# A change to a kernel

A Trainium2 kernel in raw Bass. Each change is traced through the code before it is run; then its result is given, and at the end why.

## The inputs

The reference program's inputs, by name, type and shape:

~~~text
x: float32 [16, 100, 256]
ctx_768: float32 [16, 361, 192]
mask_BxS_bk0: bool [16, 100]
g_xattn: float32 [2]
g_ffn: float32 [2]
L0_xattn_Wq: float32 [256, 256]
L0_xattn_Wkv: float32 [512, 192]
L0_ffn_gate_w: float32 [256, 8]
L0_ffn_w1: float32 [8, 256, 1024]
L0_ffn_b1: float32 [8, 1024]
L0_ffn_w2: float32 [8, 1024, 256]
L0_ffn_b2: float32 [8, 256]
L1_xattn_w_q: float32 [256, 256]
L1_xattn_b_q: float32 [256]
L1_xattn_w_k: float32 [192, 256]
L1_xattn_b_k: float32 [256]
L1_xattn_w_v: float32 [192, 256]
L1_xattn_b_v: float32 [256]
L1_xattn_w_o: float32 [256, 256]
L1_xattn_b_o: float32 [256]
L1_ffn_w1: float32 [256, 1024]
L1_ffn_b1: float32 [1024]
L1_ffn_w2: float32 [1024, 256]
L1_ffn_b2: float32 [256]
~~~

## The kernel

This version passes the check below. Parts that the changes do not touch are left out, as marked.

~~~python
from contextlib import ExitStack
import concourse.bass as bass
from concourse import mybir
F32 = mybir.dt.float32
BF16 = mybir.dt.bfloat16
U8 = mybir.dt.uint8
U32 = mybir.dt.uint32
ALU = mybir.AluOpType
ACT = mybir.ActivationFunctionType
AX = mybir.AxisListType
B, S, C = 16, 100, 256
SC, CC = 361, 192
NH, D = 16, 16
G = C // 128
# ... lines 15 to 34 left out
FIRST = 4
# ... lines 36 to 38 left out
SEG = 0.25
SEG_ROUND = 1.5 * 2.0 ** 23 * SEG
QUAD = 4
def flamingo_kernel(nc, t, out_dram):
    with ExitStack() as ctx:
        def sb(name, shape, dt=F32):
            return ctx.enter_context(nc.sbuf_tensor(name, shape, dt))
        def sem(name):
            return ctx.enter_context(nc.semaphore(name))
        x = sb("x", [S, B, C])
        mv = sb("mv", [S, B, 2])
        keep = sb("keep", [S, B])
        tg = sb("tg", [128, 4])
        ident = sb("ident", [128, 128])
# ... lines 53 to 58 stand in the diff
        eb1 = sb("eb1", [128, E, FT])
        fb1 = sb("fb1", [128, FT])
        fb2 = sb("fb2", [128, G])
        bq1 = sb("bq1", [128, G])
        bk1 = sb("bk1", [128, G])
        bv1 = sb("bv1", [128, G])
        wq, wk, wv = sb("wq", [128, G, C]), sb("wk", [128, 2, C]), sb("wv", [128, 2, C])
        gate_w = sb("gate_w", [128, G, E])
        CW = CC + LO
        context = sb("context", [128, 2, 3, CW])
        kept = nc.dram_tensor("turned_contexts", (B, 128, 2, SC), F32).ap()
        ctxT = [sb(f"ctxT{p}", [128, 2, SC]) for p in range(2)]
        ctxT.append(context[:].rearrange("p a t c -> p (a t c)")[:, 0:2 * SC].rearrange("p (g k) -> p g k", g=2))
        xn = sb("xn", [S, C])
# ... lines 73 to 89 left out
        o = sb("o", [S, C])
# ... lines 91 to 94 left out
        xe = sb("xe", [S, C])
        xnT_all = sb("xnT_all", [128, G, B, S + 1])
        xg = parts_f[0][0:S, 0:8 * C].rearrange("p (j c) -> p j c", c=C)
        w2 = sb("expert_w2", [128, FT, E, C])
# ... lines 99 to 102 left out
        b2 = probs_all[0:S, :, :, :].rearrange("p a k s -> p (a k s)")[:, 0:E * C].rearrange("p (e c) -> p e c", c=C)
        GROUPS = (slice(0, FIRST), slice(FIRST, B))
        SIZE = (FIRST, B - FIRST)
# ... lines 106 to 117 left out
        def carve(sizes):
# ... lines 119 to 122 left out
            assert at <= FT * E * C
            return pieces
        wq_rows, wkv_rows, mask_f, gates, eb1_rows, fb1_rows, stats0, mask_u8 = carve(
            (G * C, 2 * G * CW, S, 4, 128, 128, B * 6, S))
        wq_rows = wq_rows.rearrange("p (g c) -> p g c", c=C)
# ... lines 128 to 139 left out
        f_w1, f_w2, wo1, bo1, oT, biased, fixed, seg, g0, g1, chord, hidden, sums, y = carve(
            (G * F, FT * C, G * C, C, G * S, C) + 5 * (DEEP * N,) + (RING_H * N, G * N, G * N))
        f_w1 = f_w1.rearrange("p (g n) -> p g n", g=G)
        f_w2 = f_w2.rearrange("p (f c) -> p f c", c=C)
        wo1 = wo1.rearrange("p (g c) -> p g c", c=C)
# ... lines 145 to 151 left out
        rows_ps = ctx.enter_context(nc.psum_tensor("rows_ps", [128, 2, 512], F32))
        a_ps = ctx.enter_context(nc.psum_tensor("a_ps", [128, 2, 512], F32))
        st_ps = ctx.enter_context(nc.psum_tensor("st_ps", [128, 3, 512], F32))
        o_ps = ctx.enter_context(nc.psum_tensor("o_ps", [128, 512], F32))
        h_ps = [rows_ps, st_ps]
        y_ps = st_ps[0:S, 2, 0:C]
        out_sums = [st_ps, a_ps]
        turned = [bank.rearrange("p (j c) -> p j c", c=C) for bank in (st_ps[0:S, 2, :], o_ps[0:S, :])]
# ... lines 160 to 180 left out
        rstd_made = sem("rstd_made")
# ... lines 182 to 191 left out
        qf_made = sem("qf_made")
# ... lines 193 to 198 left out
        k3_made = sem("k3_made")
# ... lines 200 to 212 left out
        oT4_made = sem("oT4_made")
# ... lines 214 to 216 left out
        x_steps = sem("x_steps")
# ... lines 218 to 245 left out
        xo_steps = sem("xo_steps")
# ... lines 247 to 275 left out
        def limit_of(n):
            return B * (n // B) + B
        def filled(n, half):
            ones_again = 1 if n >= B + 1 and n % RING != 1 else 0
            return FILL * (n // RING + 1) + 16 * half * (1 + ones_again)
        def of_head(h, first, width):
            return slice(h * SW + first, h * SW + first + width)
        def by_head(r):
            return stack[r][:, 0:NH * SW].rearrange("p (h w) -> p h w", w=SW)
        def stages(layer, b):
            s = b - B * layer
            return 0 <= s + AHEAD < B, 0 <= s < B, 0 <= s - 1 < B, 0 <= s - 2 < B
        def sent(n):
            return 16 * len([k for k in range(n % RING, n + 1, RING) if k not in QUICK])
        def y_taken(k):
            return 7 * (k // TOP) + 2 * (k % TOP) + 2
# ... lines 292 to 298 stand in the diff
                def load_context(n):
                    p, b = n % 2, n % B
                    whole = t["ctx"][b, 0:2 * KSTEP, :].rearrange("(t p) c -> p t c", p=KSTEP)
                    rest = t["ctx"][b, 2 * KSTEP:SC, :]
                    sp.dma_start(context[:, p, 0:2, 0:CC], whole).then_inc(ctx_in[p], 16)
                    sp.dma_start(context[0:KEYS[2], p, 2, 0:CC], rest).then_inc(ctx_in[p], 16)
                    sp.dma_start(context[:, p, 0:2, CC:CW], whole[:, :, HI:CC]).then_inc(ctx_in[p], 16)
                    sp.dma_start(context[0:KEYS[2], p, 2, CC:CW], rest[:, HI:CC]).then_inc(ctx_in[p], 16)
                def preset_ones(r):
                    sp.dma_start(by_head(r)[SROWS:MROWS, :, S:SW],
                                 oneb[0:MROWS - SROWS, :].unsqueeze(1).to_broadcast([MROWS - SROWS, NH, SC]))\
                        .then_inc(stacked[r][1], 16)
                def fill_stack(n, half):
                    r = n % RING
# ... lines 313 to 317 left out
                def fill(n):
# ... lines 319 to 321 left out
                    sp.wait_ge(k3_made, n + 1)
# ... lines 323 to 346 left out
                def load_w2(b):
                    half, e = b % 2, b // 2
                    rows = slice(half * F // 2, (half + 1) * F // 2)
# ... lines 350 to 368 left out
                for b in range(-AHEAD, B):
                    project, rows, attend, finish = stages(0, b)
# ... lines 371 to 402 left out
                for k in range(W1_RING, CHOICES):
                    if k == TOP * FIRST:
# ... lines 405 to 415 left out
                for b in range(B, 2 * B):
                    project, rows, attend, finish = stages(1, b)
# ... lines 418 to 432 left out
            def _(pool):
# ... lines 434 to 440 left out
                for n in range(LAYERS * B):
                    pool.wait_ge(k2_made, n + 1)
                    if AHEAD <= n < B or n >= B + AHEAD:
                        pool.wait_ge(m_steps, 4 * (n - AHEAD + 1))
                    pool.tensor_tensor(parts[n % 2][:, 5, :, S:SW], krest[:], parts[n % 2][:, 3, :, S:SW], ALU.subtract)\
                        .then_inc(k3_made, 1)
                for k in range(TILES):
                    p = k % DEEP
                    pool.wait_ge(ends_made, 2 * (k + 1))
                    pool.tensor_tensor(g1[p], g1[p], g0[p], ALU.subtract).then_inc(rise_made, 1)
            @block.scalar
            def _(act):
                def root(i):
# ... lines 454 to 459 stand in the diff
                    if n >= 2:
                        act.wait_ge(pv_done, CHUNKS * (n - 1))
                    act.activation(v[n % 2][0:rows, kt, 0:NH * VS].rearrange("p (h w) -> p h w", w=VS)[:, :, 0:D],
                                   st_ps[0:rows, kt, 0:C].rearrange("p (h d) -> p h d", d=D), ACT.Copy)\
                        .then_inc(v_made, 1)
                def read_xnT(n):
                    act.wait_ge(xnT_ps, n + 1)
                    act.activation(xnT[:].rearrange("p g s -> p (g s)"), o_ps[:, 0:G * S], ACT.Copy)\
                        .then_inc(xnT_made, 1)
                def read_early(layer, j):
                    act.activation(xnT_all[:, :, j, :],
                                   o_ps[:, G * S:G * S + G * (S + 1)].rearrange("p (g w) -> p g w", g=G), ACT.Copy)\
                        .then_inc(xe_read, 1)
# ... lines 473 to 497 left out
                def read_sums(n):
                    act.wait_ge(pv_done, CHUNKS * (n + 1))
                    if n >= 1:
                        act.wait_ge(o_turned, n)
                    act.activation(oT4[:], o_ps[:, 0:CHUNKS * S], ACT.Copy).then_inc(oT4_made, 1)
                def max_rows(n):
                    r = n % RING
                    act.wait_ge(mT_ps, n + 1)
                    k = max((k for k in range(n) if k not in QUICK), default=None)
# ... lines 507 to 523 left out
                def exponentials(n, c):
                    if n == B and c == 0:
                        act.wait_ge(xo_steps, 7 * B)
                    if CHUNKS * n + c >= P_BUFS:
                        act.wait_ge(pv_done, CHUNKS * n + c - P_BUFS + 1)
                    for kt, rows in enumerate(KEYS):
                        act.wait_ge(st_made, EXP * n + 3 * c + kt + 1)
                        act.activation(probs[c % P_BUFS][0:rows, kt, :], st_ps[0:rows, kt, 0:CHUNK * S],
                                       ACT.Exp, scale=SCALE).then_inc(exp_done, 1)
# ... lines 533 to 538 left out
                def exp_logits(r):
                    act.wait_ge(top_made, r + 1)
                    act.activation(prob[r][:], logits[r][:], ACT.Exp, bias=top_logit[r][:]).then_inc(prob_made, 1)
                def send_choice(r):
                    at = slice(TOP * GROUPS[r].start, TOP * GROUPS[r].stop)
# ... lines 544 to 547 left out
                def step(layer, b):
                    project, rows, attend, finish = stages(layer, b)
                    n, m, f = b + AHEAD, b - 1, b - 2
                    s = b - B * layer
                    if finish:
                        read_sums(f)
# ... lines 554 to 556 left out
                    if attend and m in QUICK:
                        quick_rows(m, 0)
                        quick_rows(m, 1)
                    elif attend:
# ... lines 561 to 563 left out
                    if 9 <= s < 9 + FIRST:
# ... lines 565 to 567 left out
                    if s == 13 and layer == 0:
                        act.wait_ge(logits_ps, 1)
                        act.activation(logits[0][:], o_ps[0:SIZE[0], 0:E], ACT.Copy).then_inc(logits_read, 1)
                    if project and layer == 0:
                        read_ctxT(n)
                    if attend:
                        exponentials(m, 0)
                    if attend and m in QUICK:
                        quick_rows(m, 2)
                        quick_rows(m, 3)
                    if project:
                        first_k(n)
                    if attend:
                        exponentials(m, 1)
                    if s == 13 and layer == 0:
                        exp_logits(0)
                    if attend:
                        exponentials(m, 2)
                        exponentials(m, 3)
                    if finish and layer == 1:
                        read_oT(f)
                    if project:
# ... lines 590 to 597 stand in the diff
                        batches = slice(FIRST + 4 * slot + 2 * bank, FIRST + 4 * slot + 2 * bank + 2)
                        act.activation(xnT_all[:, :, batches, :],
                                       a_ps[:, bank, 0:2 * G * (S + 1)].rearrange("p (g j w) -> p g j w", g=G, j=2),
                                       ACT.Copy).then_inc(xg_read, 1)
                def gelu(k):
                    act.wait_ge(biased_made, k + 1)
                    act.activation(act_hid[k % TOP], act_hid[k % TOP], ACT.Gelu).then_inc(act_made, 1)
                def load_x(part, batches):
                    act.dma_start(x[:, batches, :], t["x"][batches, :, :].rearrange("b s c -> s b c"))\
                        .then_inc(x_in[part], 16)
                load_x(0, slice(0, SOON))
                root(0)
                act.wait_ge(wq_turned, 4)
                act.activation(wq[:].rearrange("p c (o n) -> p c o n", o=G),
                               rows_ps[:, 0, :].rearrange("p (c o n) -> p c o n", c=G, o=G), ACT.Copy)\
                    .then_inc(weights_made, 1)
                load_x(1, slice(SOON, B))
                act.wait_ge(wkv_turned, 8)
                for i, w in ((0, wk), (1, wv)):
                    act.activation(w[0:HI, 0, :], st_ps[0:HI, 0, i * C:(i + 1) * C], ACT.Copy).then_inc(weights_made, 1)
                    act.activation(w[:, 1, :], st_ps[:, 1, i * C:(i + 1) * C], ACT.Copy).then_inc(weights_made, 1)
                step(0, -2)
                step(0, -1)
                root(1)
                act.wait_ge(small_in, 5 * 16)
# ... lines 623 to 628 stand in the diff
                gelu(1)
                for slot in range(3):
                    read_group(0, slot)
                    gelu(2 + slot)
                exp_logits(1)
                gelu(5)
                send_choice(1)
                for k in range(6, 27):
                    gelu(k)
                root(4)
                gelu(27)
                gelu(28)
                read_xnT(B)
                gelu(29)
                first_k(B)
                second_k(B)
                gelu(30)
                read_xnT(B + 1)
# ... lines 647 to 653 stand in the diff
                    p = k % DEEP
                    act.wait_ge(fixed_made, k + 1)
                    if k >= DEEP:
                        act.wait_ge(offset_made, k - DEEP + 1)
                    act.activation(seg[p], fixed[p], ACT.Identity, bias=round_bias[:]).then_inc(seg_made, 1)
                def segment_ends(k):
                    p = k % DEEP
                    act.wait_ge(seg_made, k + 1)
                    if k >= DEEP:
                        act.wait_ge(chord_made, k - DEEP + 1)
                    for i, g in enumerate((g0, g1)):
                        act.activation(g[p], seg[p], ACT.Gelu, bias=gelu_bias[:, i:i + 1]).then_inc(ends_made, 1)
                def read_sum(q, g):
                    if g == 0:
                        act.wait_ge(half_made, q + 1)
                    else:
                        act.wait_ge(out_made, FT * (q + 1))
                    if q == 0:
                        act.wait_ge(ffn_in, 16 * 3)
                    else:
                        act.wait_ge(y_fixed, G * (q - 1) + g + 1)
                    act.activation(sums[g], out_sums[q % 2][:, g, 0:N], ACT.Identity, bias=fb2[:, g:g + 1])\
# ... lines 676 to 692 stand in the diff
                        read_sum(k // FT - 1, k % FT - LAG)
                for g in range(G):
                    read_sum(QUADS - 1, g)
            @block.tensor
            def _(pe):
                def project_v(n, tiles):
                    for kt in tiles:
                        if n == 0 and kt == 2:
                            pe.wait_ge(biases_made, 2)
                        if n == B:
                            if kt < 2:
                                pe.wait_ge(biased_made, CHOICES)
                            else:
                                pe.wait_ge(xo_steps, y_taken(CHOICES - 1))
# ... lines 707 to 710 left out
                    for kt in tiles:
                        rows = KEYS[kt]
                        pe.matmul(st_ps[0:rows, kt, 0:C], turned_context(n)[:, 0, kt * KSTEP:kt * KSTEP + rows], wv[:, 0, :],
                                  start=True, stop=False)
                    for kt in tiles:
                        rows, half = KEYS[kt], slice(kt % 2 * LO, (kt % 2 + 1) * LO)
                        pe.matmul(st_ps[0:rows, kt, 0:C], turned_context(n)[half, 1, kt * KSTEP:kt * KSTEP + rows],
                                  wv[half, 1, :], start=False, stop=True).then_inc(v_ps, 1)
                def turn_max(n):
                    pe.wait_ge(m_steps, 4 * (n + 1))
                    pe.wait_ge(krest_made, min(n + AHEAD + 1, limit_of(n)))
                    if n >= B + 2:
                        pe.wait_ge(out_read, n - B - 1)
                    if n in QUICK:
# ... lines 725 to 735 left out
                def turn_xn(n, early=None):
                    if n >= 1:
                        pe.wait_ge(qf_made, n)
                        pe.wait_ge(oT4_made, max(base_of(n), n - AHEAD - 1))
                    if n == B:
                        pe.wait_ge(weight_ready, 2)
                    if early is not None:
                        pe.wait_ge(xe_made, early + 1)
                        for g in range(G):
                            last = pe.matmul(o_ps[:, G * S + g * (S + 1):G * S + (g + 1) * (S + 1)],
# ... lines 746 to 748 left out
                    for g in range(G):
                        last = pe.transpose(o_ps[:, g * S:(g + 1) * S], xn[:, g * 128:(g + 1) * 128],
# ... lines 751 to 768 left out
                def project_q(n, early=None):
# ... lines 770 to 772 left out
                    for g in range(G):
                        for c in range(G):
                            last = pe.matmul(o_ps[:, g * S:(g + 1) * S], wq[:, c, g * 128:(g + 1) * 128],
                                             xnT[:, c, :], start=(c == 0), stop=(c == G - 1))
                    last.then_inc(q_ps, 1)
                def project_k(n, part):
# ... lines 779 to 787 left out
                    for g in range(G):
# ... lines 789 to 791 left out
                        else:
                            half = slice(g * LO, (g + 1) * LO)
                            pe.matmul(a_ps[:, g, 0:SC], wk[half, 1, g * 128:(g + 1) * 128], turned_context(n)[half, 1, :],
                                      start=False, stop=True).then_inc(k_ps, 1)
                def turn_sums(n):
                    pe.wait_ge(oT4_made, n + 1)
                    pe.wait_ge(krest_made, min(n + AHEAD + 3, limit_of(n)))
# ... lines 799 to 803 left out
                def turn_o(n):
                    pe.wait_ge(o_made, n + 1)
                    pe.wait_ge(mT_made, min(n + 2, limit_of(n)))
# ... lines 807 to 812 left out
                def project_out(n):
# ... lines 814 to 816 left out
                    for c in range(G):
                        last = pe.matmul(a_ps[0:S, 1, 0:C], oT[:, c, :], wo1[:, c, :],
                                         start=(c == 0), stop=(c == G - 1))
                    last.then_inc(out_ps, 1)
                def row_scores(n, i):
# ... lines 822 to 829 left out
                    for j in range(2):
# ... lines 831 to 833 left out
                        pe.matmul(rows_ps[:, j, 0:SC], stack[r][0:SROWS, of_head(h, 0, 128)],
                                  stack[r][0:SROWS, of_head(h, S, SC)], start=True, stop=True).then_inc(rows_made, 1)
                def scores_T(n, c):
                    r = n % RING
                    if n in QUICK:
                        if c == 1:
                            pe.wait_ge(mT_made, n + 1)
                        else:
                            pe.wait_ge(quick_made, 3 * QUICK.index(n) + max(c, 1))
                    elif c == 0:
                        pe.wait_ge(m_in[r], sent(n))
                        if n == 0:
                            pe.wait_ge(presets, RING + 4)
                    for kt in range(3):
                        width = KEYS[kt] if n in QUICK else 128
                        if c == 0 and n + 1 < limit_of(n):
                            pe.wait_ge(v_made, 3 * (n + 1) + kt + 1)
                        elif EXP * n + 3 * c - 3 + kt >= 0:
                            pe.wait_ge(exp_done, EXP * n + 3 * c - 3 + kt + 1)
                        for j in range(CHUNK):
                            h = ORDER[c * CHUNK + j]
                            last = pe.matmul(st_ps[0:width, kt, j * S:(j + 1) * S],
                                             stack[r][:, of_head(h, S + kt * KSTEP, width)],
                                             stack[r][:, of_head(h, 0, S)], start=True, stop=True)
                        last.then_inc(st_made, 1)
                def weighted_sums(n, c):
                    if c == 0:
                        pe.wait_ge(v_made, 3 * (n + 1))
                        pe.wait_ge(qf_made, min(n + AHEAD + 2, limit_of(n)))
                        if n >= 1:
                            pe.wait_ge(oT4_made, n)
                    for kt, rows in enumerate(KEYS):
                        pe.wait_ge(exp_done, EXP * n + 3 * c + kt + 1)
                        for j in range(CHUNK):
                            at = ORDER[c * CHUNK + j] * VS
                            last = pe.matmul(o_ps[j * VW:(j + 1) * VW, c * S:(c + 1) * S],
# ... lines 870 to 873 left out
                def project_logits(r):
                    batches = GROUPS[r]
                    if r == 0:
                        pe.wait_ge(xnT_made, B)
                        pe.wait_ge(xe_read, FIRST)
                        pe.wait_ge(small_in, 5 * 16)
                    else:
                        pe.wait_ge(xg_read, 2 * 3)
                        pe.wait_ge(oT4_made, B)
                    for g in range(G):
                        last = pe.matmul(o_ps[0:SIZE[r], 0:E], xnT_all[:, g, batches, S], gate_w[:, g, :],
                                         start=(g == 0), stop=(g == G - 1))
                    last.then_inc(logits_ps, 1)
                def spread_weights(r):
                    at = slice(TOP * GROUPS[r].start, TOP * GROUPS[r].stop)
# ... lines 889 to 894 left out
                    else:
                        pe.wait_ge(logits_read, 2)
                        place = o_ps[0:S, at]
                    pe.matmul(place, ones[0:1, 0:S], weight_row[:, at], start=True, stop=True)\
                        .then_inc(spread, 1)
                def first_product(k, halves=(0, 1)):
                    b, j, r = k // TOP, k % TOP, k % W1_RING
                    if 0 in halves:
# ... lines 903 to 909 left out
                        if b >= FIRST:
                            pe.wait_ge(xg_read, 2 * ((b - FIRST) // 4 + 1))
# ... lines 912 to 919 left out
                def second_product(k):
# ... lines 921 to 925 left out
                    else:
                        pe.wait_ge(xo_steps, y_taken(k - 1))
# ... lines 928 to 931 left out
                def turn_group(layer, slot):
                    n = 3 * layer + slot
                    pe.wait_ge(xg_made, 4 * (n + 1))
                    if slot == 0:
# ... lines 936 to 946 left out
                def hidden_tile(k):
# ... lines 948 to 955 left out
                    for g in range(G):
                        last = pe.matmul(rows_ps[:, f % H_BANKS, 0:N], f_w1[:, g, f * 128:(f + 1) * 128],
# ... lines 958 to 986 left out
                def keep_busy(place, count):
                    for i in range(count):
                        pe.matmul(place, ident[:], wq[:, 0, :], start=True, stop=True)
                def step(layer, b):
                    project, rows, attend, finish = stages(layer, b)
                    n, m, f = b + AHEAD, b - 1, b - 2
                    s = b - B * layer
                    early = FIRST * layer + s - 9 if 9 <= s < 9 + FIRST else None
# ... lines 995 to 997 left out
                    if attend:
# ... lines 999 to 1001 left out
                            first_product(0)
                        else:
                            hidden_tile(0)
                    if project:
                        turn_xn(n, early)
                    if rows:
                        project_v(b, (2,))
                        row_scores(b, 1)
                    if s == 13 and layer == 0:
                        project_logits(0)
                    if project:
                        if layer == 0:
                            turn_context(n)
# ... lines 1015 to 1035 stand in the diff
                    if project:
                        project_k(n, 1)
                    if rows:
                        row_scores(b, 4)
                    if attend:
                        scores_T(m, 1)
                        weighted_sums(m, 0)
                    if s == B - 1 and layer == 0:
                        spread_weights(0)
                    if s == 0:
                        pe.wait_ge(v_made, 3 * b + 1)
                        keep_busy(st_ps[:, 0, 0:C], 2)
                    if rows:
                        row_scores(b, 5)
                    if attend:
                        scores_T(m, 2)
                        weighted_sums(m, 1)
                    if s == 0:
                        pe.wait_ge(v_made, 3 * b + 1)
                        keep_busy(st_ps[:, 0, 0:C], 3)
                    if rows:
                        row_scores(b, 6)
                    if attend:
                        scores_T(m, 3)
                    if finish:
                        turn_sums(f)
                    if s == 0:
                        pe.wait_ge(v_made, 3 * b + 1)
                        keep_busy(st_ps[:, 0, 0:C], 3)
                    if rows:
                        row_scores(b, 7)
                    if attend:
# ... lines 1068 to 1070 left out
                    if attend:
# ... lines 1072 to 1076 left out
                pe.transpose(rows_ps[0:S, 1, 0:B], mask_f, ident[0:B, 0:B]).then_inc(mask_turned, 1)
                pe.wait_ge(wq_in, 16)
                for c in range(G):
                    for p in range(G):
                        pe.transpose(rows_ps[:, 0, (c * G + p) * 128:(c * G + p + 1) * 128],
                                     wq_rows[:, p, c * 128:(c + 1) * 128], ident[:]).then_inc(wq_turned, 1)
                pe.wait_ge(wkv_in, 2 * 16)
                for i in range(2 * G):
                    pe.transpose(st_ps[0:HI, 0, i * 128:(i + 1) * 128], wkv_rows[:, i, 0:HI], ident[:])\
                        .then_inc(wkv_turned, 1)
                    pe.transpose(st_ps[:, 1, i * 128:(i + 1) * 128], wkv_rows[:, i, HI:CW], ident[:])\
                        .then_inc(wkv_turned, 1)
                pe.wait_ge(consts, 4)
                pe.wait_ge(weights_made, 5)
                step(0, -2)
                pe.wait_ge(small_in, 5 * 16)
# ... lines 1093 to 1099 stand in the diff
                first_product(1)
                turn_sums(B - 1)
                for k in range(CHOICES):
                    if k == TOP * FIRST:
                        pe.wait_ge(at_in[1], 16)
                    second_product(k)
                    if k == 3:
                        project_logits(1)
                    if k == 28:
                        project_q(B)
                        project_k(B, 0)
                        project_k(B, 1)
                    if k == 30:
                        project_q(B + 1)
# ... lines 1114 to 1126 left out
                for b in range(B, 2 * B + 1):
                    step(1, b)
# ... lines 1129 to 1143 left out
            def _(dve):
                def add_eps(i, made, count):
                    which, batches = ROOTS[i]
                    dve.wait_ge(made, count)
                    dve.tensor_scalar(rstd[which][:, batches], mv[:, batches, 1], EPS, None, ALU.add)\
                        .then_inc(eps_added, 1)
                def invert(i):
                    which, batches = ROOTS[i]
                    dve.wait_ge(rooted, i + 1)
                    dve.reciprocal(rstd[which][:, batches], rstd[which][:, batches]).then_inc(rstd_made, 1)
                def mask_rows(i):
                    batches = ROOTS[i][1]
                    dve.wait_ge(rstd_made, i + 1)
# ... lines 1157 to 1159 left out
                def normalise(n):
                    b = n % B
                    if n >= 1:
                        dve.wait_ge(xnT_ps, n)
                    if n < B:
                        dve.wait_ge(scaled_made, 1 if b < SOON else 2)
                        scale = scaled[:, b:b + 1]
                    else:
                        dve.wait_ge(rstd_made, 5 if b < 12 else 6)
                        scale = rstd[2][:, b:b + 1]
                    dve.tensor_scalar(xn[:], x[:, b, :], mv[:, b, 0:1], scale, ALU.subtract, ALU.mult)\
                        .then_inc(xn_made, 1)
                def normalise_early(layer, j):
                    dve.wait_ge(rstd_made, 3 + 4 * layer)
                    if layer + j >= 1:
                        dve.wait_ge(xe_turned, FIRST * layer + j)
                    dve.tensor_scalar(xe[:], x[:, j, :], mv[:, j, 0:1], rstd[1 + 2 * layer][:, j:j + 1],
# ... lines 1177 to 1183 stand in the diff
                        b = FIRST + 4 * slot + i
                        dve.tensor_scalar(xg[:, 4 * (n % 2) + i, :], x[:, b, :], mv[:, b, 0:1],
                                          rstd[1 + 2 * layer][:, b:b + 1], ALU.subtract, ALU.mult).then_inc(xg_made, 1)
                def q_slot(n, slot):
                    return parts[n % 2][:, slot, :, 0:S]
                def read_q(n):
                    dve.wait_ge(q_ps, n + 1)
                    if n < B:
                        dve.tensor_copy(qf[:].rearrange("p g s -> p (g s)"), o_ps[:, 0:G * S]).then_inc(qf_made, 1)
                    else:
                        if n == B:
                            dve.wait_ge(later_in, 10 * 16)
                        dve.tensor_tensor(qf[:], o_ps[:, 0:G * S].rearrange("p (g s) -> p g s", g=G),
                                          bq1[:].unsqueeze(2).to_broadcast([128, G, S]), ALU.add).then_inc(qf_made, 1)
                def cut_q(n, piece):
                    if piece == 0:
                        dve.wait_ge(qf_made, n + 1)
# ... lines 1201 to 1222 left out
                def rest_of_k(n):
                    dve.wait_ge(k1_made, n + 1)
                    if n >= 1:
                        dve.wait_ge(k2_made, n)
                        dve.wait_ge(k3_made, n)
# ... lines 1228 to 1247 left out
                def read_out(n):
# ... lines 1249 to 1251 left out
                    dve.tensor_tensor(biased, a_ps[0:S, 1, 0:C], bo1, ALU.add).then_inc(out_read, 1)
                def add_to_x(n, piece):
                    layer, b = layer_of(n), n % B
                    if piece == 1:
# ... lines 1256 to 1261 left out
                        dve.scalar_tensor_tensor(out=x[:, b, :], in0=o[:] if layer == 0 else biased,
                                                 scalar=tg[0:S, layer:layer + 1], in1=x[:, b, :],
                                                 op0=ALU.mult, op1=ALU.add).then_inc(x_steps, 1)
                        return
                    dve.wait_ge(x_steps, 4 * n + piece - 1)
                    if piece == 2:
                        dve.bn_stats(stats[:], x[:, b, :]).then_inc(x_steps, 1)
                    elif piece == 3:
                        dve.bn_aggr(mv_now[:], stats[:]).then_inc(x_steps, 1)
                    else:
                        dve.tensor_scalar(mv[:, b, :], mv_now[:], 1.0, None, ALU.mult).then_inc(x_steps, 1)
                def row_max(n, i):
                    if i == 0 and n >= 1:
                        dve.wait_ge(m_steps, 4 * n)
                    if n % B in SINGLE:
                        for j in range(2):
                            h = i + j * HG
                            dve.wait_ge(rows_made, NH * n + 2 * i + j + 1)
                            dve.tensor_reduce(rowmax[:, h:h + 1], rows_ps[0:S, j, 0:SC], AX.X, ALU.max)\
                                .then_inc(rows_read, 1)
                        return
                    dve.wait_ge(rows_made, NH * n + 2 * i + 2)
                    dve.tensor_reduce(rowmax[:, i:NH:HG], rows_ps[0:S, :, 0:SC], AX.X, ALU.max).then_inc(rows_read, 2)
# ... lines 1285 to 1299 left out
                def read_logits(r):
                    dve.wait_ge(logits_ps, r + 1)
                    dve.tensor_copy(logits[r][:], o_ps[0:SIZE[r], 0:E]).then_inc(logits_read, 1)
# ... lines 1303 to 1325 left out
                def read_weights(r):
                    at = slice(TOP * GROUPS[r].start, TOP * GROUPS[r].stop)
                    dve.wait_ge(spread, r + 1)
                    place = a_ps[0:S, 1, at] if r == 0 else o_ps[0:S, at]
                    dve.tensor_copy(weight_all[:, at], place).then_inc(weight_ready, 1)
                def add_hidden_bias(k):
# ... lines 1332 to 1334 left out
                    if k == TOP * FIRST:
# ... lines 1336 to 1347 left out
                def add_output(k):
# ... lines 1349 to 1351 left out
                    if k == 0:
                        dve.wait_ge(b2_in, 16)
                        dve.wait_ge(x_steps, 4 * B)
                        dve.wait_ge(weight_ready, 1)
                    if k == TOP * FIRST:
# ... lines 1357 to 1359 left out
                    if j == 1:
                        dve.wait_ge(xo_steps, n)
                    dve.scalar_tensor_tensor(out=xb, in0=b2[:, e, :], scalar=w, in1=xb, op0=ALU.mult, op1=ALU.add)\
                        .then_inc(xo_steps, 1)
                    dve.wait_ge(y_made, k + 1)
                    dve.wait_ge(xo_steps, n + 1)
                    dve.scalar_tensor_tensor(out=xb, in0=y_ps, scalar=w, in1=xb, op0=ALU.mult, op1=ALU.add)\
                        .then_inc(xo_steps, 1)
                    if j == 1:
                        dve.wait_ge(xo_steps, n + 2)
                        dve.bn_stats(stats[:], xb).then_inc(xo_steps, 1)
                        dve.wait_ge(xo_steps, n + 3)
                        dve.bn_aggr(mv_now[:], stats[:]).then_inc(xo_steps, 1)
                        dve.wait_ge(xo_steps, n + 4)
                        dve.tensor_scalar(mv[:, b, :], mv_now[:], 1.0, None, ALU.mult).then_inc(xo_steps, 1)
                def step(layer, b):
                    project, rows, attend, finish = stages(layer, b)
                    n, m, f = b + AHEAD, b - 1, b - 2
# ... lines 1378 to 1393 stand in the diff
                        row_max(b, 1)
                    if late is not None:
                        add_to_x(late, 3)
                        add_to_x(late, 4)
                    if project:
                        read_q(n)
                    if rows:
                        row_max(b, 2)
                    if s == 13 and layer == 0:
                        find_top(0)
                    if project:
                        cut_q(n, 0)
                        cut_q(n, 1)
                    if project and n + 1 < limit_of(n):
                        normalise(n + 1)
                    if rows:
                        row_max(b, 3)
                    if 8 <= s < 8 + FIRST:
                        normalise_early(layer, s - 8)
                    if project:
                        cut_q(n, 2)
                        cut_q(n, 3)
# ... lines 1416 to 1423 stand in the diff
                        rest_of_k(n)
                    if rows:
                        row_max(b, 5)
                    if project:
                        repeat_k(n)
                    if s == B - 1 and layer == 0:
                        read_weights(0)
                    if rows:
                        row_max(b, 6)
                    if finish:
                        normalise_sums(f)
                    if rows:
                        row_max(b, 7)
                    for piece in range(4):
                        if rows:
                            cut_max(b, piece)
# ... lines 1440 to 1447 stand in the diff
                dve.memset(gelu_bias[:, 0:1], -SEG_ROUND).then_inc(consts, 1)
                dve.memset(gelu_bias[:, 1:2], SEG - SEG_ROUND).then_inc(consts, 1)
                dve.memset(round_bias[:], SEG_ROUND - ROUND).then_inc(consts, 1)
                def x_stats(batches):
                    for b in range(batches.start, batches.stop):
                        dve.bn_stats(stats0[:, b, :], x[:, b, :]).then_inc(stats_done, 1)
                    for b in range(batches.start, batches.stop):
                        dve.wait_ge(stats_done, b + 1)
                        dve.bn_aggr(mv[:, b, :], stats0[:, b, :]).then_inc(mv_done, 1)
                dve.wait_ge(x_in[0], 16)
                x_stats(slice(0, SOON))
                add_eps(0, mv_done, SOON)
                dve.wait_ge(mask_turned, 1)
                dve.tensor_copy(keep[:], rows_ps[0:S, 1, 0:B]).then_inc(keep_made, 1)
                invert(0)
# ... lines 1463 to 1467 left out
                step(0, -2)
                dve.wait_ge(x_in[1], 16)
                x_stats(slice(SOON, B))
                add_eps(1, mv_done, B)
# ... lines 1472 to 1480 left out
                step(0, -1)
                invert(1)
                mask_rows(1)
                for b in range(B + 1):
                    step(0, b)
                add_hidden_bias(0)
                add_hidden_bias(1)
                step(0, B + 1)
                add_eps(3, x_steps, 4 * B)
                invert(3)
# ... lines 1491 to 1505 left out
                for k in range(6, 28):
                    add_output(k)
                    if k == 24:
                        add_eps(4, xo_steps, 7 * 12)
                    if k == 25:
                        invert(4)
# ... lines 1512 to 1529 left out
                for b in range(B, 2 * B):
                    step(1, b)
                def fix_input(k):
# ... lines 1533 to 1536 left out
                    dve.tensor_scalar(fixed[p], rows_ps[:, f % H_BANKS, 0:N], fb1[:, f:f + 1], ROUND - SEG / 2,
# ... lines 1538 to 1571 left out
                    dve.scalar_tensor_tensor(out=x[:, b:b + 2, :], in0=turned[i], scalar=tg[0:S, 3:4],
                                             in1=x[:, b:b + 2, :], op0=ALU.mult, op1=ALU.add).then_inc(x_final, 1)
                read_out(2 * B - 3)
                for piece in range(1, 5):
                    add_to_x(2 * B - 3, piece)
                fix_input(0)
                fix_input(1)
                normalise_sums(2 * B - 2)
                read_out(2 * B - 2)
                normalise_sums(2 * B - 1)
                for piece in range(1, 5):
                    add_to_x(2 * B - 2, piece)
                offset(0)
                offset(1)
# ... lines 1586 to 1592 stand in the diff
                    q, f = k // FT, k % FT
                    if k < TILES:
                        fix_input(k)
                    fix_hidden(k - 2)
                    if k <= TILES:
                        rise(k - 1)
                    if FT <= k < TILES and f in (LAG + 1, LAG + 2):
# ... lines 1600 to 1607 stand in the diff
                        make_chord(k - 1)
                    if k >= 2 * FT and f < PAIRS:
                        add_final(q - 2, f)
                for g in range(G):
                    fix_sum(QUADS - 1, g)
                for i in range(PAIRS):
                    add_final(QUADS - 1, i)
_INS = {"x": "x", "ctx_768": "ctx", "mask_BxS_bk0": "mask", "g_xattn": "g_xattn", "g_ffn": "g_ffn",
        "L0_xattn_Wq": "Wq", "L0_xattn_Wkv": "Wkv",
        "L0_ffn_gate_w": "gate_w", "L0_ffn_w1": "e_w1", "L0_ffn_b1": "e_b1", "L0_ffn_w2": "e_w2", "L0_ffn_b2": "e_b2",
        "L1_xattn_w_q": "w_q", "L1_xattn_b_q": "b_q", "L1_xattn_w_k": "w_k", "L1_xattn_b_k": "b_k",
        "L1_xattn_w_v": "w_v", "L1_xattn_b_v": "b_v", "L1_xattn_w_o": "w_o", "L1_xattn_b_o": "b_o",
        "L1_ffn_w1": "f_w1", "L1_ffn_b1": "f_b1", "L1_ffn_w2": "f_w2", "L1_ffn_b2": "f_b2"}
def kernel(**inputs):
# ... lines 1622 to 1631 left out
    out = nc.dram_tensor("out_x", (B, S, C), F32, kind="ExternalOutput").ap()
# ... lines 1633 to 1635 left out
~~~

## The check

Each version is built for the chip and then run in the instruction-level simulator with its race detector on. The run must end, and the outputs must be finite and agree with the reference within bounds. A version can fail by a data race, a semaphore race, a deadlock, NaN or inf, wrong values, a read of memory that it has not written, or a refusal by the build. The simulator fills memory that was never written with NaN and refuses most reads of bytes that still belong to an earlier tile. The race detector takes semaphore waits and drains, with what follows from them, as order. Queue order serves between TensorE's matmuls and transposes, except in the row-tile case below; on another engine it does not order a compute instruction's write after an earlier compute instruction's read, whatever the distance. It also counts as data races, when nothing orders them, two engines on one PSUM bank and 32-partition quadrant, reads included; two matmuls from different row tiles of one tiling mode into one bank and quadrant; and two Pool instructions in which different Q7 cores both read or both write the same 16 partitions, the cores being counted from each operand's start partition. A wait on an engine's compute instruction covers its earlier compute instructions. Most reads of SBUF or PSUM bytes last written under another tensor's name are refused, padding included.

## Change 1, to the kernel above

~~~diff
--- before.py
+++ after.py
@@ -53,6 +53,7 @@
         identb = sb("identb", [128, 128], BF16)
         turn = sb("turn", [S, S + 1])
         ones = sb("ones", [1, 128])
+        spare = sb("spare", [1, 1])
         oneb = sb("oneb", [MROWS - SROWS, SC], BF16)
         gelu_bias = sb("gelu_bias", [128, 2])
         round_bias = sb("round_bias", [128, 1])
@@ -292,7 +293,7 @@
         SINGLE = range(B)
         QUICK = tuple(B * layer + b for layer in range(LAYERS) for b in range(B - 3, B))
         ROOTS = ((0, slice(0, SOON)), (0, slice(SOON, B)), (1, GROUPS[0]), (1, GROUPS[1]),
-                 (2, slice(0, 12)), (2, slice(12, B)), (3, GROUPS[0]), (3, GROUPS[1]))
+                 (2, slice(0, 12)), (2, slice(12, B)), (3, GROUPS[0]), (3, slice(FIRST, 12)), (3, slice(12, B)))
         with nc.Block() as block:
             @block.sync
             def _(sp):
@@ -454,6 +455,10 @@
                     which, batches = ROOTS[i]
                     act.wait_ge(eps_added, i + 1)
                     act.activation(rstd[which][:, batches], rstd[which][:, batches], ACT.Sqrt).then_inc(rooted, 1)
+                def exp_table():
+                    act.activation(spare[:], ones[:, 0:1], ACT.Exp)
+                def gelu_table():
+                    act.activation(spare[:], ones[:, 0:1], ACT.Gelu)
                 def read_v(n, kt):
                     rows = KEYS[kt]
                     act.wait_ge(v_ps, 3 * n + kt + 1)
@@ -590,8 +595,16 @@
                         second_k(n)
                     if s == 14 and layer == 0:
                         send_choice(0)
-                    if s == 7:
-                        root(2 + 4 * layer)
+                    if s == 7 and layer == 0:
+                        root(2)
+                    if s == 7 and layer == 1:
+                        root(5)
+                        root(6)
+                    if s == 14 and layer == 1:
+                        root(7)
+                        exp_table()
+                    if s == 0 and layer == 1:
+                        exp_table()
                 def read_group(layer, slot):
                     act.wait_ge(xg_turned, 3 * layer + slot + 1)
                     for bank in range(2):
@@ -623,6 +636,7 @@
                 act.activation(tg[:], gates, ACT.Tanh).then_inc(weights_made, 1)
                 for b in range(B + 1):
                     step(0, b)
+                gelu_table()
                 read_sums(B - 1)
                 gelu(0)
                 root(3)
@@ -647,7 +661,6 @@
                 gelu(31)
                 first_k(B + 1)
                 second_k(B + 1)
-                root(5)
                 for b in range(B, 2 * B + 1):
                     step(1, b)
                 def segment(k):
@@ -676,17 +689,18 @@
                         .then_inc(sum_read, 1)
                 act.wait_ge(biases_made, 2)
                 act.wait_ge(consts, 4)
-                read_sums(2 * B - 1)
+                gelu_table()
                 segment(0)
                 segment(1)
+                read_sums(2 * B - 1)
                 segment_ends(0)
                 read_oT(2 * B - 1)
                 segment_ends(1)
                 for k in range(2, TILES):
                     segment(k)
-                    if k == 2:
-                        root(7)
                     segment_ends(k)
+                    if k == 5:
+                        root(8)
                     if k in (6, 8, 10):
                         read_group(1, (k - 6) // 2)
                     if k >= FT and k % FT in (LAG, LAG + 1):
@@ -1015,21 +1029,15 @@
                         if s == 13 and layer == 0:
                             pe.wait_ge(logits_read, 1)
                         project_q(n, early)
-                    if s in (B - 2, B - 1):
-                        pe.wait_ge(qf_made, limit_of(b))
-                        pe.wait_ge(oT4_made, b - 1)
-                        keep_busy(o_ps[:, 0:C], 2)
+                    if attend and m in QUICK:
+                        scores_T(m, 0)
                     if rows:
                         row_scores(b, 2)
                     if project:
                         project_k(n, 0)
-                    if s in (B - 2, B - 1):
-                        pe.wait_ge(qf_made, limit_of(b))
-                        pe.wait_ge(oT4_made, b - 1)
-                        keep_busy(o_ps[:, 0:C], 2)
                     if rows:
                         row_scores(b, 3)
-                    if attend:
+                    if attend and m not in QUICK:
                         scores_T(m, 0)
                     if s == B and layer == 1:
                         hidden_tile(1)
@@ -1093,7 +1101,10 @@
                 pe.transpose(st_ps[:, 2, 0:E * FT], eb1_rows, ident[0:E * FT, 0:E * FT])
                 keep_busy(rows_ps[:, 0, 0:C], 6)
                 pe.transpose(st_ps[:, 2, E * FT:E * FT + FT], fb1_rows, ident[0:FT, 0:FT]).then_inc(biases_turned, 1)
-                for b in range(-1, B + 1):
+                step(0, -1)
+                pe.wait_ge(k3_made, 1)
+                keep_busy(rows_ps[:, 0, 0:C], 11)
+                for b in range(B + 1):
                     step(0, b)
                 pe.wait_ge(at_in[0], 16)
                 pe.wait_ge(w2_in, 16 * TOP * E)
@@ -1177,7 +1188,7 @@
                                       ALU.subtract, ALU.mult).then_inc(xe_made, 1)
                 def normalise_group(layer, slot):
                     n = 3 * layer + slot
-                    dve.wait_ge(rstd_made, 4 + 4 * layer)
+                    dve.wait_ge(rstd_made, 4 if layer == 0 else 8 + slot // 2)
                     if n >= 2:
                         dve.wait_ge(xg_turned, n - 1)
                     for i in range(4):
@@ -1378,16 +1389,17 @@
                     s = b - B * layer
                     late = f - 1 if finish and f > B * layer else None
                     if s == 8:
+                        if layer == 1:
+                            invert(5)
                         invert(2 + 4 * layer)
                     if late is not None:
                         if layer == 1:
                             read_out(late)
                         add_to_x(late, 1)
-                    if rows:
-                        row_max(b, 0)
                     if b == B and layer == 1:
                         add_output(31)
-                        add_eps(5, xo_steps, 7 * B)
+                    if rows:
+                        row_max(b, 0)
                     if late is not None:
                         add_to_x(late, 2)
                     if rows:
@@ -1416,8 +1428,8 @@
                         repeat_q(n)
                     if s == 14 and layer == 0:
                         choose(0)
-                    if b == B and layer == 1:
-                        invert(5)
+                    if s == B - 1 and layer == 1:
+                        invert(7)
                     if rows:
                         row_max(b, 4)
                     if project:
@@ -1440,8 +1452,13 @@
                     if layer == 0 and s == B + 1:
                         for piece in range(1, 5):
                             add_to_x(f, piece)
-                    if s == 7:
-                        add_eps(2 + 4 * layer, x_steps, 4 * (B * layer + FIRST))
+                    if s == 7 and layer == 0:
+                        add_eps(2, x_steps, 4 * FIRST)
+                    if s == 7 and layer == 1:
+                        add_eps(5, xo_steps, 7 * B)
+                        add_eps(6, x_steps, 4 * (B + FIRST))
+                    if s == 14 and layer == 1:
+                        add_eps(7, x_steps, 4 * (B + 12))
                 dve.wait_ge(mask_in, 16)
                 dve.tensor_copy(mask_f, mask_u8[:]).then_inc(mask_cast, 1)
                 dve.memset(ones[:], 1.0).then_inc(consts, 1)
@@ -1586,7 +1603,7 @@
                 read_out(2 * B - 1)
                 for piece in range(1, 5):
                     add_to_x(2 * B - 1, piece)
-                add_eps(7, x_steps, 4 * 2 * B)
+                add_eps(8, x_steps, 4 * 2 * B)
                 rise(0)
                 make_chord(0)
                 for k in range(2, TILES + 2):
@@ -1600,8 +1617,8 @@
                         fix_sum(q - 1, f - LAG - 1)
                     if k < TILES:
                         offset(k)
-                    if k == 3:
-                        invert(7)
+                    if k == 7:
+                        invert(8)
                     if k in (4, 6, 8):
                         normalise_group(1, (k - 4) // 2)
                     if k <= TILES:
~~~

### Trace

1. Hunks in order.
- `spare` [1,1] in SBUF.
- ROOTS grows to 9: index 7 becomes (3, 4:12), index 8 is (3, 12:16).
- `exp_table`, `gelu_table` write `spare`, read `ones`.
- ACT step: layer 1 s=7 roots 5 and 6, s=14 root 7, table calls at s=14 and s=0.
- ACT: a `gelu_table` before `read_sums(B - 1)`, `root(5)` removed before layer 1, `read_sums(2 * B - 1)` after two segments, root 8 at k=5.
- PE step: `scores_T(m, 0)` earlier for QUICK m (st_ps), four-matmul filler on o_ps removed with its waits.
- PE start: wait `k3_made` 1, 11 filler matmuls on rows_ps bank 0.
- DVE: `normalise_group` wait, `invert(5)` at s=8, `add_output(31)` before `row_max(b, 0)`, `invert(7)` at s=15, add_eps 5/6 at s=7, 7 at s=14, 8 in the tail, `invert(8)` at k=7.

2. `spare` and `ones`. Is `ones` written before ACT reads it? `dve.memset(ones[:], 1.0)` precedes `add_eps(0, ...)` on DVE, and ACT `root(0)` waits `eps_added` 1, which covers earlier DVE instructions. The first `gelu_table` comes far later. The source and output are both [1,1] fp32 in SBUF, legal for ScalarE; `spare` is never read. Growth is a few bytes, so no sum is needed.

3. Are the writes to `spare` mutually ordered, given no increment? First gelu_table, then exp_table at b=16: between them `gelu(0)` increments `act_made`, and the later `biased_made` and `xg_turned` waits come back through products and `xo_steps`. ACT increments after the table call cover it, and ACT then waits on results of those. From b=16 to b=30 the `exp_done` / `st_made` loop does the same; from b=30 to the tail, `exponentials(30, ...)` and `(31, ...)` do. Closed by `act.wait_ge(st_made, EXP * n + 3 * c + kt + 1)`.

4. Sequence of `eps_added`, `rooted`, `rstd_made`. DVE add_eps order is 0, 1, 2, 3, 4 (k=24), 5 and 6 (b=23), 7 (b=30), 8 (tail). ACT roots run 0, 1, 2, 3, 4, 5, 6, 7, 8. Inverts run 0 to 4, 5 and 6 at b=24, 7 at b=31, 8 at k=7. Each `root(i)` waits i+1 and each `invert(i)` waits `rooted` i+1; the orders agree.

5. Does normalise in layer 1 get rstd[2] in time? It needs `rstd_made` 6 when b>=12. `normalise(n + 1)` with n = b+2 reaches batch 12 at s=9; at s=8 it is batch 11, needing 5. `invert(5)` stands at the head of s=8. Is mv[12:16] still layer 0's at s=7? `late` = b-3 = 20, so layer 1 has rewritten batches 0 to 4 only. `add_eps(5, xo_steps, 7 * B)` reads the right values. `normalise_early` wants 3+4=7, which is `invert(6)` at s=8.

6. `add_eps(7, x_steps, 4 * (B + 12))` wants 112. At b=30 late=27, and its piece 4 brings x_steps to 4*28 = 112 inside that step. Batches 0..11 are n=16..27, so slice 4:12 is complete. `add_eps(6)` wants 80, while late=20 has brought 84.

7. Can ACT `root(7)` at the end of step 30 close a cycle? It waits for the end of DVE step 30. That needs PE row_scores(30, 7) and turn_sums(28), which need ACT's `read_sums(28)`, quick rows, v reads and exponentials(29, 0..2), all before `root(7)` in ACT's step. Nothing printed there needs ACT step 31. Closed by `exponentials(m, 3)` standing before the root.

8. Tail groups: slots 0 and 1 (batches 4..11) wait `8 + slot // 2` = 8, satisfied at b=31 by `invert(7)`. Slot 2 (12..15) at k=8 waits 9, and `invert(8)` is issued at k=7. It needs ACT `root(8)` after `segment_ends(5)`, hence fixed_made 6 and old chord/offset counts, which DVE produces before k=7. `eps_added` 9 comes before the DVE loop. No cycle.

9. The earlier `rstd_made` 8 drops an ordering after `read_sums(31)` for writes into `xg` over parts_f[0]. Can the stack DMAs still be reading? DVE has passed `row_max(31, 7)`, whose `rows_made` comes from PE matmuls that read the filled stacks, and `normalise_sums(2 * B - 1)` precedes k=4 too. The parts were consumed before those matmuls.

10. Removed `root(5)` held ACT until `add_output(31)` was over. What can ACT now overwrite? probs (b2 lies there) is guarded by `if n == B and c == 0: act.wait_ge(xo_steps, 7 * B)`. The st_ps bank 2 read by `read_v(16, 2)` follows PE's wait on y_taken(31) = 105+2+2 = 109, after y_ps was read. `first_k(16)` and `(17)` already preceded the old root. Lines placing v and act_hid are left out.

11. `add_output(31)` before `row_max(16, 0)`: it needs y_made 32, from `second_product(31)`, issued before PE step(1, 16), and gelu(31) precedes ACT's step. PE project_v(16, kt=2) needs the add itself, so moving it earlier only frees it.

12. Early `scores_T(m, 0)`, m in {13, 14, 15, 29, 30, 31}, b = m+1. Project is false at s=14, 15, 16, so q/k work is not crossed. Waits: quick_made 3i+1, and v_made 3(m+1)+kt+1 for s=14, 15. ACT makes quick rows before exponentials(m, 0) and needs no later row_scores in its printed lines. For m=15 or 31 the `exp_done` branch (previous item's last chunk) protects st_ps. The lines of quick_rows and part of ACT's step are left out. st_ps reuse is protected by waits inside scores_T itself.

13. Filler removal lost `qf_made` limit and `oT4_made` b-1. The next o_ps writer, `weighted_sums(m, 0)`, waits v_made 3b, qf_made min(m+4, limit) = limit, and oT4_made m = b-1. The same values remain.

14. New filler: k3_made 1 needs k2_made 1, produced from PE step(0, -2) by ACT/DVE; Pool n=0 has no m_steps wait. PE has already issued step(0, -1). rows_ps bank 0 was last read by ACT into wq, covered by `pe.wait_ge(weights_made, 5)`; DVE's mask read is in bank 1. The first row_scores follow on the same queue with start=True.

15. ACT tail: segments 0 and 1 wait fixed_made 1, 2. DVE issues `fix_input(0)`, `(1)` before `normalise_sums(2 * B - 2)` and `(2 * B - 1)`. They need hidden_tile(0) and (1), both inside PE step(1, 32), and `read_out(29)`, whose oT came in ACT step 31. None of these needs read_sums(31), so delaying it closes no cycle; it keeps its own pv_done and o_turned waits.

16. Weighing: no printed line yields a fault. The riskiest access is the earlier `scores_T(m, 0)` into st_ps, closed by its v_made / exp_done and quick_made waits; next is the lost root(5) barrier, closed by the `xo_steps, 7 * B` guard. Residual doubt lies in omitted aliases and waits. The forecast is a pass.

Verdict before the run: it passes the check (chance of passing: 82 in 100).

### Result

The version passed the check.

## Why change 1 passed

A near version produced NaN or inf:

~~~text
NonfiniteError: stack0 has 26 nan elements, 0.2051767676767677%
~~~

From that version to this one:

~~~diff
--- before.py
+++ after.py
@@ -1030,5 +1030,5 @@
                             pe.wait_ge(logits_read, 1)
                         project_q(n, early)
-                    if m in QUICK:
+                    if attend and m in QUICK:
                         scores_T(m, 0)
                     if rows:
~~~

The riskiest place is the earlier `scores_T(m, 0)`, now guarded by `if attend and m in QUICK:`. `QUICK` is 13, 14, 15, 29, 30, 31, and `stages` sets attend by `0 <= s - 1 < B`.

Batch step b=16 runs twice on TensorE: `step(0, 16)` has s=16 and attend true, while `step(1, 16)` has s=0 and attend false. Both have m=15. With `if m in QUICK:` alone, the second call issues `scores_T(15, 0)` again.

Its waits do not hold it back. `quick_made` 7 and the `exp_done` counts of item 14's last chunk were met in layer 0, since `exponentials(15, ...)` has long run. The matmuls then read `stack[15 % RING]` outside item 15's lifetime.

The message names NaN in `stack0`, which is likely that operand; RING's value and the fill lines are not printed. The three extra `st_made` increments would also push every later count ahead of its scores (not run).

With attend in the condition, the early and late calls split on `m in QUICK` and `m not in QUICK`, so each item gets `scores_T(m, 0)` once. The rule comes from the code's own guards and counts; the printed lines do not show what put the 26 NaN elements in `stack0`.

On a chip. No chip run of this version is shown, and a pass in the simulator leaves that open.

The trace in hindsight. The forecast was right. Steps 12 and 16 chose the right place, the early `scores_T(m, 0)`, and step 12's waits recount correctly: `quick_made` 3i+1, `v_made` for m=13 and 14, `exp_done` for m=15.

Step 12 wrote b = m+1 but did not note that b=16 occurs in both layers. There the attend term, not a wait, prevents a second issue; step 16's closing reason is therefore incomplete.

Steps 9, 10 and 12 leaned on left-out lines for the parts readers, the placing of v and act_hid, and quick_rows. The pass settles those doubts for the simulator, as it does the lost `root(5)` barrier and the tail order.

To carry over. When a guarded call moves to a new place in a step function run for overlapping indices in two layers, evaluate the whole guard at the shared boundary index in both. Waits on counts already met do not stop a second issue.
